# A change to a kernel

A Trainium2 kernel in Tile. Each change is traced through the code before it is run; then its result is given, and at the end why.

## The inputs

From the reference program:

~~~python
kernel_name = 'mk_conv_preact_d4_conv_nhwc96_7db3f0'
~~~

The reference program's inputs, by name, type and shape:

~~~text
x: float32 [8, 48, 48, 96]
L0_conv_in_proj_w: float32 [384, 96]
L0_conv_conv_w: float32 [192, 1, 3, 3]
L0_conv_conv_b: float32 [192]
L0_conv_x_proj_weight: float32 [4, 38, 192]
L0_conv_dt_projs_weight: float32 [4, 192, 6]
L0_conv_dt_projs_bias: float32 [4, 192]
L0_conv_A_logs: float32 [768, 16]
L0_conv_Ds: float32 [768]
L0_conv_out_norm_w: float32 [192]
L0_conv_out_norm_b: float32 [192]
L0_conv_out_proj_w: float32 [96, 192]
L1_conv_W1: float32 [384, 96]
L1_conv_b1: float32 [384]
L1_conv_W2: float32 [96, 384]
L1_conv_b2: float32 [96]
L1_conv_coef: float32 [384, 3]
L2_conv_in_w: float32 [4, 96, 384]
L2_conv_conv_w: float32 [4, 192, 4]
L2_conv_conv_b: float32 [4, 192]
L2_conv_xproj_w: float32 [4, 192, 38]
L2_conv_dt_w: float32 [4, 6, 192]
L2_conv_dt_b: float32 [4, 192]
L2_conv_A_log: float32 [4, 192, 16]
L2_conv_Dp: float32 [4, 192]
L2_conv_outp_w: float32 [4, 192, 96]
L2_conv_out_w: float32 [384, 96]
L2_conv_out_b: float32 [96]
L3_conv_in_proj_w: float32 [384, 96]
L3_conv_conv_w: float32 [192, 1, 3, 3]
L3_conv_conv_b: float32 [192]
L3_conv_x_proj_w: float32 [4, 38, 192]
L3_conv_dt_projs_w: float32 [4, 192, 6]
L3_conv_dt_projs_b: float32 [4, 192]
L3_conv_A_logs: float32 [768, 16]
L3_conv_Ds: float32 [768]
L3_conv_ln_g: float32 [192]
L3_conv_ln_b: float32 [192]
L3_conv_out_proj_w: float32 [96, 192]
~~~

## The kernel

This version passes the check below. Parts that the changes do not touch are left out, as marked.

~~~python
from contextlib import ExitStack
import numpy as np
import concourse.bass as bass
import concourse.tile as tile
from concourse import mybir
from concourse._compat import with_exitstack
F32 = mybir.dt.float32
AF = mybir.ActivationFunctionType
ALU = mybir.AluOpType
PSUM = bass.MemoryType.PSUM
DRAM = bass.MemoryType.DRAM
H, W, C = 48, 48, 96
L = H * W
DH = 96
NS = 16
NK = 4
R = 6
NBC = 2 * NS + R
P = 128
SEG = 48
BLKS = [(0, 10), (10, 10), (20, 10), (30, 10), (40, 8)]
BMAX = 480
NG = 8
UP = 96
# ... lines 25 to 27 left out
ON_POOL = (3,)
DIRS_SS = [(False, False), (True, False), (False, True), (True, True)]
DIRS_L2 = [(False, False), (False, True), (True, False), (True, True)]
def seq(t, col):
    if len(t.shape) == 2:
        return t.rearrange("p (h w) -> p w h" if col else "p (h w) -> p h w", w=W)
    return t.rearrange("p a (h w) -> p a w h" if col else "p a (h w) -> p a h w", w=W)
def rows(t, n):
    return t[:, :n].rearrange("p (r s) -> p r s", s=SEG)
class Block:
    def __init__(self, job, k, blk, first, last, rev):
        self.job, self.k, self.blk, self.first, self.last, self.rev = job, k, blk, first, last, rev
        self.r0, self.nr = BLKS[blk]
        self.n = self.nr * SEG
@with_exitstack
def vss_stack_kernel(ctx: ExitStack, tc: tile.TileContext, i: dict, out: bass.AP):
    nc = tc.nc
    nb = i["x"].shape[0]
    ctx.enter_context(tc.manual_schedule())
    const = ctx.enter_context(tc.tile_pool(name="const", bufs=1))
    dram = ctx.enter_context(tc.tile_pool(name="dram", bufs=1, space=DRAM))
    small = ctx.enter_context(tc.tile_pool(name="small", bufs=2))
    def images(name):
        return [dram.tile([C, L], F32, tag=f"{name}{b}", name=f"{name}{b}") for b in range(nb)]
    x1, x2, x3 = images("x1"), images("x2"), images("x3")
    def weights(pool, names):
        w = {}
        for name in names:
            shape = list(i[name].shape)
# ... lines 57 to 63 stand in the diff
    nc.gpsimd.memset(ones, 1.0 / (2 * DH))
    mean = const.tile([DH, DH], F32, tag="mean", name="mean")
    nc.gpsimd.memset(mean, 1.0 / (2 * DH))
    def negexp(a):
        nc.scalar.activation(a, a, AF.Exp)
        nc.scalar.mul(a, a, -1.0)
    def broadcast(pool, name):
        n = i[name].shape[1]
        t = pool.tile([DH, n], F32, tag=f"w_{name}", name=f"w_{name}")
        nc.sync.dma_start(t, i[name].to_broadcast([DH, n]))
        return t
    def group_norm(x, into, psum):
        st = small.tile([C, 6, nc.vector.BN_STATS_DIM], F32, tag="st", name="st")
        for n in range(6):
            nc.vector.bn_stats(st[:, n, :], x[:, 8 * n:8 * n + 8, :])
            if n % 2:
                yield
        mv = small.tile([C, 2], F32, tag="mv", name="mv")
        nc.vector.bn_aggr(mv, st)
        yield
        pm = psum()
        nc.tensor.matmul(pm[:C, :1], lhsT=wc["gmat"], rhs=mv[:, 0:1], start=True, stop=True)
        yield
        gm = small.tile([C, 1], F32, tag="gm", name="gm")
        nc.vector.tensor_copy(gm, pm[:C, :1])
        dev = small.tile([C, 1], F32, tag="dev", name="dev")
# ... lines 90 to 98 stand in the diff
        rs = small.tile([C, 1], F32, tag="rs", name="rs")
        nc.scalar.activation(rs, pv[:C, :1], AF.Sqrt, bias=eps5[:C])
        yield
        nc.vector.reciprocal(rs, rs)
        shift = small.tile([C, 1], F32, tag="shift", name="shift")
        nc.vector.scalar_tensor_tensor(shift, gm, -1.0, rs, ALU.mult, ALU.mult)
        yield
        for r0, nr in BLKS:
            nc.scalar.activation(into(r0, nr), x[:, r0:r0 + nr, :], AF.Identity, bias=shift, scale=rs)
            yield
    def scans(dirs, restart, a, pools, ps, stage1, diag, done, side):
# ... lines 110 to 130 stand in the diff
            o = pools["dbu"].tile([P, 3, BMAX], F32, tag="dbu", name="dbu")
# ... lines 132 to 146 stand in the diff
            da = ps("da", 3)
            das[t, g] = da
            nc.scalar.activation(da[:, :b.n], b.got[half][:, g, 0, :], AF.Exp, scale=a[:, b.k, ci:ci + 1])
        def scan(t, g):
            b, half, sg = groups[t]
            n = b.n
            ci = half * 12 + sg * 3 + g
            if g == 0:
                hs[t] = pools["h"].tile([P, 3, BMAX], F32, tag="h", name="h")
            init = 0.0 if b.first or restart else carry[:, ci:ci + 1]
            o, da, db = hs[t][:, g, :n], das.pop((t, g))[:, :n], dbus[t][:, g, :n]
            if b.rev:
                o, da, db = o[:, ::-1], da[:, ::-1], db[:, ::-1]
            nc.vector.tensor_tensor_scan(o, da, db, init, ALU.mult, ALU.add)
        def keep(t):
            b, half, sg = groups[t]
            if b.last or restart:
                return
            ci = half * 12 + sg * 3
            at = 0 if b.rev else b.n - 1
            nc.scalar.copy(carry[:, ci:ci + 3], hs[t][:, :, at])
        def make_hc(t):
# ... lines 169 to 180 stand in the diff
                nc.tensor.matmul(y[32 * g:32 * g + 32, :n], lhsT=wc["red"], rhs=hc[:, g, :n],
                                 start=(sg == 0), stop=(sg == 3 and diag is None))
            if sg == 3:
                if diag is not None:
                    nc.tensor.matmul(y[:DH, :n], lhsT=diag[:, b.k, half, :], rhs=b.ub[:, half, :n], start=False, stop=True)
                later.setdefault(at + 1, []).append(lambda: follow(b, half, at + 1))
# ... lines 187 to 253 stand in the diff
    def scan_pools(stack):
        def pool(name, bufs, **kw):
            return stack.enter_context(tc.tile_pool(name=name, bufs=bufs, **kw))
# ... lines 257 to 286 stand in the diff
        def pool(name, bufs, **kw):
            return stack.enter_context(tc.tile_pool(name=name, bufs=bufs, **kw))
        wt, big, zp, lnp, xio = pool("wt", 1), pool("big", 3), pool("z", 2), pool("ln", 2), pool("xio", 2)
        zdr = pool("zdr", 3, space=DRAM)
        w = weights(wt, [f"{l}_{n}" for n in ("in", "cb", "xp", "dtb", "a", "d", "nw", "nb", "out")])
        dtw = wt.tile([NBC, NK, 2, DH], F32, tag="dtw", name="dtw")
        nc.sync.dma_start(dtw[2 * NS:], i[f"{l}_dtw"])
        a = w[f"{l}_a"]
        negexp(a)
        dsum = wt.tile([DH, 2], F32, tag="dsum", name="dsum")
        nc.vector.tensor_reduce(dsum, w[f"{l}_d"], mybir.AxisListType.X, ALU.add)
        taps = broadcast(wt, f"{l}_cw").rearrange("p (t e) -> p t e", t=9)
        nc.vector.tensor_mul(taps, taps, w[f"{l}_in"][:, :2 * DH].unsqueeze(1).to_broadcast([DH, 9, 2 * DH]))
        wnb = wt.tile([DH, 2, C], F32, tag="wnb", name="wnb")
        for half in range(2):
            nc.scalar.activation(wnb[:, half, :], w[f"{l}_out"][:, half, :], AF.Identity, scale=w[f"{l}_nb"][:, half:half + 1])
        xpad = wt.tile([C, H + 2, W + 2], F32, tag="xpad", name="xpad")
        nc.gpsimd.memset(xpad, 0.0)
        us, yss, zs = {}, {}, {}
        def side_psum():
# ... lines 307 to 314 stand in the diff
            for r0, nr in BLKS:
                n = nr * SEG
                for half in range(2):
                    pu = side_psum()
                    for slot in range(7):
                        for tap in ((0, 1), (2, 3), (4,), (5,), (6,), (7,), (8,))[slot]:
                            dy, dx = tap // 3, tap % 3
                            nc.tensor.matmul(pu[:DH, :n], lhsT=taps[:, tap, half * DH:(half + 1) * DH],
# ... lines 323 to 329 stand in the diff
                    s = slice(r0 * W, r0 * W + n)
# ... lines 331 to 338 stand in the diff
            for r0, nr in BLKS:
                n = nr * SEG
                s = slice(r0 * W, r0 * W + n)
                pm = side_psum()
                for half in range(2):
                    nc.tensor.matmul(pm[:DH, :n], lhsT=mean, rhs=y[:, half, s], start=(half == 0), stop=(half == 1))
                yield
                yc = y[:, :, s]
                nc.vector.tensor_sub(yc, yc, pm[:DH, :n].unsqueeze(1).to_broadcast([DH, 2, n]))
                yield
                sq = lnp.tile([DH, 2, BMAX], F32, tag="sq", name="sq", bufs=1)
                nc.scalar.activation(sq[:, :, :n], yc, AF.Square)
                yield
                pv = side_psum()
                for c in range(n // CH):
                    for half in range(2):
                        nc.tensor.matmul(pv[:CH, c:c + 1], lhsT=sq[:, half, c * CH:(c + 1) * CH], rhs=ones,
                                         start=(half == 0), stop=(half == 1))
                yield
                nc.vector.tensor_copy(var[:, r0 * W // CH:(r0 * W + n) // CH], pv[:CH, :n // CH])
                yield
            nc.scalar.activation(var, var, AF.Sqrt, bias=eps5[:CH])
            yield
            nc.vector.reciprocal(var, var)
            yield
# ... lines 364 to 370 stand in the diff
                pr = side_psum()
                for c in range(n // CH):
                    at = r0 * W // CH + c
                    nc.tensor.matmul(pr[:DH, c * CH:(c + 1) * CH], lhsT=var[:, at:at + 1].to_broadcast([CH, DH]),
                                     rhs=wc["ident"], start=True, stop=True)
                yield
                for half in range(2):
                    nc.vector.scalar_tensor_tensor(y[:, half, s], y[:, half, s], w[f"{l}_nw"][:, half:half + 1], pr[:DH, :n],
                                                   ALU.mult, ALU.mult)
                yield
                nc.gpsimd.tensor_mul(y[:, :, s], y[:, :, s], z[:, :, :n])
                po = side_psum()
                for half in range(2):
                    nc.tensor.matmul(po[:C, :n], lhsT=wnb[:, half, :], rhs=z[:, half, :n], start=(half == 0), stop=False)
                yield
                for half in range(2):
                    nc.tensor.matmul(po[:C, :n], lhsT=w[f"{l}_out"][:, half, :], rhs=y[:, half, s],
                                     start=False, stop=(half == 1))
                yield
                nc.vector.tensor_add(xi[:, :n], xi[:, :n], po[:C, :n])
                nc.sync.dma_start(xout[b][:, s], xi[:, :n])
# ... lines 392 to 397 stand in the diff
                    yield
# ... lines 399 to 439 stand in the diff
                yss[b.job] = big.tile([DH, 2, L], F32, tag="big", name="ysum")
            ysum = yss[b.job][:, half]
            if b.k == 0:
                s = slice(b.r0 * W, b.r0 * W + n)
                nc.vector.scalar_tensor_tensor(ysum[:, s], us[b.job][:, half, s], dsum[:, half:half + 1], y[:DH, :n],
                                               ALU.mult, ALU.add)
            else:
                o = seq(ysum, dirs[b.k][0])[:, b.r0:b.r0 + b.nr, :]
# ... lines 448 to 453 stand in the diff
            pass
        scans(dirs, False, a, pools, ps, stage1, None, done, side)
        for _ in post(nb - 1):
            pass
        stack.close()
    def lines(xin, xout):
        stack = ExitStack()
# ... lines 461 to 481 stand in the diff
                    nc.tensor.matmul(p[:DH, :C], lhsT=wl["l2_outpt"][:, k, half, :], rhs=wl["l2_out"][:, k, :],
                                     start=True, stop=True)
                    nc.scalar.copy(wo[:, k, half, :], p[:DH, :C])
        pad = 3
        xpads = []
        for n in range(2):
            t = wt.tile([C, H + 2 * pad, W + 2 * pad], F32, tag=f"xpad{n}", name=f"xpad{n}")
# ... lines 489 to 501 stand in the diff
            if col:
                xp = xp.rearrange("p h w -> p w h")
# ... lines 504 to 552 stand in the diff
            n = b.n
            if half == 0:
                gated[b] = gp.tile([DH, 2, BMAX], F32, tag="gated", name="gated")
            nc.vector.tensor_mul(gated[b][:, half, :n], b.zb[:, half, :n], y[:DH, :n])
            if half == 0:
                return []
            got = {}
            def project():
                got["o"] = ps("s1", 2)
                t = gated.pop(b)
                for h in range(2):
                    nc.tensor.matmul(got["o"][:C, :n], lhsT=wo[:, b.k, h, :], rhs=t[:, h, :n], start=(h == 0), stop=(h == 1))
            def add():
                xv = seq(xs[b.job], dirs[b.k][0])[:, b.r0:b.r0 + b.nr, :]
                v = rows(got["o"][:C], n)
                if b.k == 0:
                    nc.vector.scalar_tensor_tensor(xv, v, w["l2_outb"], xv, ALU.add, ALU.add)
                else:
# ... lines 571 to 583 stand in the diff
        stack.close()
    def spectral(xin, xout):
        stack = ExitStack()
        def pool(name, bufs, **kw):
            return stack.enter_context(tc.tile_pool(name=name, bufs=bufs, **kw))
        wt, xpool, xnp, img, row, pp = (pool("wt", 1), pool("x", 2), pool("xn", 1), pool("img", 4), pool("row", 2),
                                        pool("ps", 1, space=PSUM))
        def ps(tag, bufs):
            return pp.tile([P, 512], F32, tag=tag, name=f"ps_{tag}", bufs=bufs)
        w = weights(wt, ("l1_w1", "l1_w1h", "l1_b1", "l1_w2", "l1_b2", "l1_coef", "upt", "downt"))
        coef, w2 = w["l1_coef"], w["l1_w2"]
        w2q = wt.tile([P, NM, C], F32, tag="w2q", name="w2q")
        w2l = wt.tile([P, NM, C], F32, tag="w2l", name="w2l")
        c01 = wt.tile([P, NM], F32, tag="c01", name="c01")
        nc.vector.tensor_mul(c01, coef[:, :, 1], w["l1_b1"])
        nc.vector.tensor_add(c01, c01, coef[:, :, 0])
        for m in range(NM):
            nc.vector.tensor_scalar(w2q[:, m, :], w2[:, m, :], coef[:, m, 2:3], None, ALU.mult)
            nc.vector.tensor_scalar(w2l[:, m, :], w2[:, m, :], coef[:, m, 1:2], None, ALU.mult)
        wlin = wt.tile([C, C], F32, tag="wlin", name="wlin")
        p = ps("a", 3)
        for m in range(NM):
            nc.tensor.matmul(p[:C, :C], lhsT=w["l1_w1h"][:, m, :], rhs=w2l[:, m, :], start=(m == 0), stop=(m == NM - 1))
        nc.scalar.copy(wlin, p[:C, :C])
        p = ps("a", 3)
        for m in range(NM):
            nc.tensor.matmul(p[:C, :1], lhsT=w2[:, m, :], rhs=c01[:, m:m + 1], start=(m == 0), stop=(m == NM - 1))
        bias = wt.tile([C, 1], F32, tag="bias", name="bias")
        nc.vector.tensor_add(bias, p[:C, :1], w["l1_b2"])
        def load(b):
            x = xpool.tile([C, L], F32, tag="x", name="x")
            nc.sync.dma_start(x, xin[b])
            return x
        nxt = load(0)
        for b in range(nb):
            x = nxt
            if b + 1 < nb:
                nxt = load(b + 1)
            xn = xnp.tile([C, L], F32, tag="xn", name="xn")
            for _ in group_norm(seq(x, False), lambda r0, nr: seq(xn, False)[:, r0:r0 + nr, :], lambda: ps("a", 3)):
                pass
            xr = seq(xn, False)
            xt = img.tile([H, W, C], F32, tag="img", name="xt")
            for w0 in range(0, W, 5):
                nw = min(5, W - w0)
                pt = ps("a", 3)
                for j in range(nw):
                    nc.tensor.transpose(pt[:H, j * C:(j + 1) * C], xr[:, :, w0 + j], wc["ident"])
                nc.scalar.copy(xt[:, w0:w0 + nw, :].rearrange("p a c -> p (a c)"), pt[:H, :nw * C])
            up = [img.tile([W, C, UP // 2], F32, tag="img", name=f"up{n}") for n in range(2)]
            for c0 in range(0, C, 5):
                ncs = min(5, C - c0)
                pu = ps("a", 3)
                for j in range(ncs):
                    nc.tensor.matmul(pu[:W, j * UP:(j + 1) * UP], lhsT=xt[:, :, c0 + j], rhs=w["upt"],
                                     start=True, stop=True)
                v = pu[:W, :ncs * UP].rearrange("p (c h) -> p c h", h=UP)
                nc.scalar.copy(up[0][:, c0:c0 + ncs, :], v[:, :, :UP // 2])
                nc.vector.tensor_copy(up[1][:, c0:c0 + ncs, :], v[:, :, UP // 2:])
# ... lines 643 to 645 left out
            def widen(n):
                h0, nh = rows5[n]
                px = ps("a", 3)
                for j in range(nh):
                    hh = h0 + j
                    nc.tensor.matmul(px[:C, j * UP:(j + 1) * UP], lhsT=up[hh // (UP // 2)][:, :, hh % (UP // 2)],
                                     rhs=w["upt"], start=True, stop=True)
                xus[n] = row.tile([C, 5 * UP], F32, tag="xu", name="xu")
                nc.vector.tensor_copy(xus[n][:, :nh * UP], px[:C, :nh * UP])
            def hidden(n):
                m5 = rows5[n][1] * UP
                hqs[n] = row.tile([P, NM, 5 * UP], F32, tag="hq", name="hq")
                for m in range(NM):
                    ph = ps("h", 3)
                    nc.tensor.matmul(ph[:, :m5], lhsT=w["l1_w1"][:, m * P:(m + 1) * P], rhs=xus[n][:, :m5],
                                     start=True, stop=True)
                    nc.scalar.activation(hqs[n][:, m, :m5], ph[:, :m5], AF.Square, bias=w["l1_b1"][:, m:m + 1])
            def narrow(n):
                h0, nh = rows5[n]
                xu, hq = xus.pop(n), hqs.pop(n)
                py = ps("y", 2)
# ... lines 667 to 675 left out
            last = len(rows5) - 1
            for n in range(-1, last + 2):
                if n + 1 <= last:
                    widen(n + 1)
                if 0 <= n <= last:
# ... lines 681 to 683 left out
            yh = img.tile([UP, C, W], F32, tag="img", name="yh")
            for c0 in range(0, C, 10):
                ncs = min(10, C - c0)
                pd = ps("a", 3)
                for j in range(ncs):
                    c = c0 + j
                    nc.tensor.matmul(pd[:UP, j * W:(j + 1) * W], lhsT=ym[c // (C // 2)][:, :, c % (C // 2)],
                                     rhs=w["downt"], start=True, stop=True)
                nc.scalar.copy(yh[:, c0:c0 + ncs, :].rearrange("p c w -> p (c w)"), pd[:UP, :ncs * W])
            for w0 in range(0, W, 10):
                nw = min(10, W - w0)
                po = ps("a", 3)
                for j in range(nw):
                    nc.tensor.matmul(po[:C, j * H:(j + 1) * H], lhsT=yh[:, :, w0 + j], rhs=w["downt"],
                                     start=True, stop=True)
                xv = seq(x, True)[:, w0:w0 + nw, :]
                nc.vector.scalar_tensor_tensor(xv, rows(po[:C], nw * H), bias, xv, ALU.add, ALU.add)
            nc.sync.dma_start(xout[b], x)
        stack.close()
    ss2d("l0", i["x"], x1)
    spectral(x1, x2)
    lines(x2, x3)
    ss2d("l3", x3, out)
def _halves(a):
    a = a.reshape(*a.shape[:-1], 2, DH)
# ... lines 709 to 717 stand in the diff
    f = np.arange(-lo, lo + 1)
    wave = np.cos(2 * np.pi * ((n[:, None] - n[None, :]) % UP)[..., None] * f / UP)
    up = 2.0 / UP * wave.sum(-1)[:, ::2]
    edge = np.where(np.abs(f) == lo, 0.5, 1.0)
    down = 1.0 / UP * (wave * edge).sum(-1)[::2, :]
    return np.float32(up.T), np.float32(down.T)
def _layouts(v):
    x = v["x"]
    d = {"x": x.transpose(0, 3, 1, 2).reshape(x.shape[0], C, L)}
    for l, p, names in (
        ("l0", "L0_conv_", ("x_proj_weight", "dt_projs_weight", "dt_projs_bias", "out_norm_w", "out_norm_b")),
        ("l3", "L3_conv_", ("x_proj_w", "dt_projs_w", "dt_projs_b", "ln_g", "ln_b")),
    ):
        xp, dtw, dtb, nw, nb = (v[p + n] for n in names)
        d[f"{l}_in"] = v[p + "in_proj_w"].T
        d[f"{l}_cw"] = v[p + "conv_w"].reshape(2 * DH, 9).T.reshape(1, -1)
        d[f"{l}_cb"] = _halves(v[p + "conv_b"])
        d[f"{l}_xp"] = _bc_first(xp.reshape(NK, NBC, 2, DH).transpose(3, 0, 2, 1))
        d[f"{l}_dtw"] = dtw.reshape(NK, 2, DH, R).transpose(3, 0, 1, 2)
        d[f"{l}_dtb"] = _halves(dtb)
        d[f"{l}_a"] = _per_chunk(v[p + "A_logs"])
        d[f"{l}_d"] = _halves(v[p + "Ds"].reshape(NK, 2 * DH)).transpose(0, 2, 1)
        d[f"{l}_nw"] = _halves(nw)
# ... lines 741 to 747 stand in the diff
    d["l2_dtw"] = v[p + "dt_w"].reshape(NK, R, 2, DH).transpose(1, 0, 2, 3)
    d["l2_dtb"] = _halves(v[p + "dt_b"])
    d["l2_a"] = _per_chunk(v[p + "A_log"])
    d["l2_d"] = _halves(v[p + "Dp"])
    d["l2_outpt"] = v[p + "outp_w"].reshape(NK, 2, DH, C).transpose(3, 0, 1, 2)
    d["l2_out"] = v[p + "out_w"].reshape(NK, C, C).transpose(1, 0, 2)
    d["l2_outb"] = v[p + "out_b"].reshape(C, 1)
    p = "L1_conv_"
    d["l1_w1"] = v[p + "W1"].T
    d["l1_w1h"] = v[p + "W1"].reshape(NM, P, C).transpose(1, 0, 2)
    d["l1_b1"] = v[p + "b1"].reshape(NM, P).T
    d["l1_w2"] = v[p + "W2"].T.reshape(NM, P, C).transpose(1, 0, 2)
    d["l1_b2"] = v[p + "b2"].reshape(C, 1)
    d["l1_coef"] = v[p + "coef"].reshape(NM, P, 3).transpose(1, 0, 2)
# ... lines 762 to 770 stand in the diff
    from concourse.bass_utils import run_bass_kernel_spmd
    arrays = {f"in_{k}_dram": a for k, a in _layouts({k: np.asarray(a) for k, a in inputs.items()}).items()}
    nc = bacc.Bacc("TRN2", target_bir_lowering=False, num_devices=1)
    ins = {k[3:-5]: nc.dram_tensor(k, a.shape, mybir.dt.from_np(a.dtype), kind="ExternalInput").ap()
           for k, a in arrays.items()}
    nb = arrays["in_x_dram"].shape[0]
    out = nc.dram_tensor("out_0_dram", (nb, C, L), F32, kind="ExternalOutput").ap()
    with tile.TileContext(nc) as tc:
        vss_stack_kernel(tc, ins, out)
    r = run_bass_kernel_spmd(nc, [arrays], core_ids=[0])
    y = r.results[0]["out_0_dram"]
    return np.ascontiguousarray(y.reshape(nb, C, H, W).transpose(0, 2, 3, 1))
~~~

## The check

Each version is built for the chip and then run in the instruction-level simulator with its race detector on. The run must end, and the outputs must be finite and agree with the reference within bounds. A version can fail by a data race, a semaphore race, a deadlock, NaN or inf, wrong values, a read of memory that it has not written, or a refusal by the build. The simulator fills memory that was never written with NaN and refuses most reads of bytes that still belong to an earlier tile. Tile gives a tile its slot at its first write; tiles of one tag take their slots in the order in which the code first writes them, while other ready work may be reordered; a deadlock over slots is found when the kernel is built. The race detector takes semaphore waits and drains, with what follows from them, as order. Queue order serves between TensorE's matmuls and transposes, except in the row-tile case below; on another engine it does not order a compute instruction's write after an earlier compute instruction's read, whatever the distance. It also counts as data races, when nothing orders them, two engines on one PSUM bank and 32-partition quadrant, reads included; two matmuls from different row tiles of one tiling mode into one bank and quadrant; and two Pool instructions in which different Q7 cores both read or both write the same 16 partitions, the cores being counted from each operand's start partition. A wait on an engine's compute instruction covers its earlier compute instructions. Most reads of SBUF or PSUM bytes last written under another tensor's name are refused, padding included.

## Change 1, to the kernel above

~~~diff
--- before.py
+++ after.py
@@ -57,7 +57,7 @@
             w[name] = pool.tile(shape, F32, tag=f"w_{name}", name=f"w_{name}")
             nc.sync.dma_start(w[name], i[name])
         return w
-    wc = weights(const, ("gmat", "ident", "red", "selb"))
+    wc = weights(const, ("gmat", "ident", "red"))
     eps5 = const.tile([P, 1], F32, tag="eps5", name="eps5")
     nc.gpsimd.memset(eps5, 1e-5)
     ones = const.tile([DH, 1], F32, tag="ones", name="ones")
@@ -90,9 +90,8 @@
         nc.vector.tensor_sub(dev, mv[:, 0:1], gm)
         nc.vector.tensor_mul(dev, dev, dev)
         nc.vector.tensor_add(dev, dev, mv[:, 1:2])
-        yield
-        yield
-        yield
+        for _ in range(7):
+            yield
         pv = psum()
         nc.tensor.matmul(pv[:C, :1], lhsT=wc["gmat"], rhs=dev, start=True, stop=True)
         yield
@@ -110,21 +109,26 @@
         blocks = [Block(job, k, blk, n == 0, n == len(BLKS) - 1, dirs[k][1])
                   for job in range(nb) for k in range(NK)
                   for n, blk in enumerate(range(len(BLKS))[::-1 if dirs[k][1] else 1])]
-        groups = [(b, half, sg) for b in blocks for half in range(2) for sg in range(4)]
+        groups = [(b, half, sg) for b in blocks for sg in range(4) for half in range(2)]
+        nt = len(groups)
         carry = pools["carry"].tile([P, 24], F32, tag="carry", name="carry")
-        dbus, das, hs, bps, bss, cs, ys = {}, {}, {}, {}, {}, {}, {}
+        dbus, das, hs, bps, bcs, ys = {}, {}, {}, {}, {}, {}
         later = {}
         def load_dd(b, half):
             t = pools["dd"].tile([P, 3 * 2 * BMAX], F32, tag="dd", name="dd")
-            for s in range(4):
-                nc.sync.dma_start(t[32 * s:32 * s + 32, :6 * b.n], b.dd[half])
+            nc.sync.dma_start(t[:, :6 * b.n], b.dd[half].unsqueeze(1).to_broadcast([32, 4, 6 * b.n]))
             b.got[half] = t[:, :6 * b.n].rearrange("p (g t n) -> p g t n", g=3, t=2)
-        def load_row(t, which, tag, bufs):
+        def load_bc(t):
             b, half, sg = groups[t]
-            r = pools["row"].tile([P, BMAX], F32, tag=tag, name=tag, bufs=bufs)
-            n0 = which * NS + 4 * sg
-            nc.sync.dma_start(r[:, :b.n], b.bcd[n0:n0 + 4, :b.n].unsqueeze(1).to_broadcast([4, 32, b.n]))
-            return r
+            r = pools["bc"].tile([P, 2, BMAX], F32, tag="bc", name="bc")
+            rows4 = b.bcd[8 * sg:8 * sg + 8, :].rearrange("(s w) n -> s (w n)", w=2)
+            nc.sync.dma_start(r.rearrange("p w n -> p (w n)"), rows4.unsqueeze(0).to_broadcast([32, 4, 2 * BMAX]))
+            bcs[t] = bcs[t + 1] = r
+        def copy_b(t):
+            b, half, sg = groups[t]
+            p = ps("b", 1)
+            nc.scalar.copy(p[:, :b.n], bcs[t][:, 0, :b.n])
+            bps[t] = bps[t + 1] = p
         def make_dbu(t):
             b, half, sg = groups[t]
             n = b.n
@@ -132,15 +136,9 @@
             dbus[t] = o
             du = b.got[half][:, :, 1, :]
             if sg in ON_POOL:
-                nc.gpsimd.tensor_mul(o[:, :, :n], du, bss.pop(t)[:, :n].unsqueeze(1).to_broadcast([P, 3, n]))
+                nc.gpsimd.tensor_mul(o[:, :, :n], du, bcs[t][:, 0, :n].unsqueeze(1).to_broadcast([P, 3, n]))
             else:
                 nc.vector.tensor_mul(o[:, :, :n], du, bps.pop(t)[:, :n].unsqueeze(1).to_broadcast([P, 3, n]))
-        def make_b(t):
-            b, half, sg = groups[t]
-            if sg in ON_POOL:
-                return
-            bps[t] = ps("b", 1)
-            nc.tensor.matmul(bps[t][:, :b.n], lhsT=wc["selb"][:, sg, :], rhs=b.bcl[:NS, :b.n], start=True, stop=True)
         def make_da(t, g):
             b, half, sg = groups[t]
             ci = half * 12 + sg * 3 + g
@@ -169,12 +167,12 @@
             b, half, sg = groups[t]
             n = b.n
             nc.gpsimd.tensor_mul(dbus[t][:, :, :n], hs.pop(t)[:, :, :n],
-                                 cs.pop(t)[:, :n].unsqueeze(1).to_broadcast([P, 3, n]))
+                                 bcs.pop(t)[:, 1, :n].unsqueeze(1).to_broadcast([P, 3, n]))
         def reduce(t, at):
             b, half, sg = groups[t]
             n = b.n
             if sg == 0:
-                ys[b, half] = ps("y", 1)
+                ys[b, half] = ps("y", 2)
             y = ys[b, half]
             hc = dbus.pop(t)
             for g in range(3):
@@ -187,67 +185,57 @@
         def follow(b, half, at):
             for n, step in done(b, half, ys.pop((b, half))):
                 later.setdefault(at + n, []).append(step)
-        def stage1_all(b):
+        def stage1_of(b):
             b.got = {}
-            for step in stage1(b):
+            sources(b, pools)
+            return stage1(b)
+        for b in blocks[:2]:
+            for step in stage1_of(b):
                 step()
-        for b in blocks[:2]:
-            stage1_all(b)
         for half in range(2):
             load_dd(blocks[0], half)
-        nt = len(groups)
-        for t in range(min(3, nt)):
-            cs[t] = load_row(t, 1, "c", 4)
-        make_b(0)
+        load_bc(0)
+        load_bc(2)
+        copy_b(0)
         make_dbu(0)
         for g in range(3):
             make_da(0, g)
-        make_b(1)
         steps, beside = [], None
         for t, (b, half, sg) in enumerate(groups):
-            slot = t % NG
+            slot, nblk = t % NG, t // NG
             if slot == 0:
-                nxt = blocks[t // NG + 2:t // NG + 3]
-                steps = []
-                if nxt:
-                    nxt[0].got = {}
-                    steps = stage1(nxt[0])
+                steps = stage1_of(blocks[nblk + 2]) if nblk + 2 < len(blocks) else []
                 if b.k == 0 and b.first:
                     beside = side(b.job)
-            if slot in (1, 5) and t // NG + 1 < len(blocks):
-                load_dd(blocks[t // NG + 1], slot // 4)
-            if t + 3 < nt:
-                cs[t + 3] = load_row(t + 3, 1, "c", 4)
-            for ahead in (t + 3,):
-                if ahead < nt and groups[ahead][2] in ON_POOL:
-                    bss[ahead] = load_row(ahead, 0, "bs", 2)
+            if slot in (2, 3) and nblk + 1 < len(blocks):
+                load_dd(blocks[nblk + 1], slot - 2)
+            if t % 2 and t + 3 < nt:
+                load_bc(t + 3)
             if t + 1 < nt and groups[t + 1][2] not in ON_POOL:
                 make_dbu(t + 1)
-            if t + 2 < nt:
-                make_b(t + 2)
-                if groups[t + 2][2] in ON_POOL:
-                    make_dbu(t + 2)
+            if t + 2 < nt and groups[t + 2][2] in ON_POOL:
+                make_dbu(t + 2)
             now = later.pop(t, [])
             for g in range(3):
                 scan(t, g)
                 if t + 1 < nt:
                     make_da(t + 1, g)
-                if g == 0:
+                if g == 0 and t % 2 == 0 and t + 2 < nt and groups[t + 2][2] not in ON_POOL:
+                    copy_b(t + 2)
+                if g == 1:
                     for step in now:
                         step()
             keep(t)
             make_hc(t)
-            if slot < len(steps):
-                steps[slot]()
-            next(beside, None)
             if t > 0:
                 reduce(t - 1, t)
-            if (slot == NG - 1) and b.k == NK - 1 and b.last:
+            next(beside, None)
+            for step in steps[slot:slot + 1] if slot < NG - 1 else steps[slot:]:
+                step()
+            if slot == NG - 1 and b.k == NK - 1 and b.last:
                 for _ in beside:
                     pass
         reduce(nt - 1, nt)
-        for t in sorted(later):
-            pass
         while later:
             for step in later.pop(min(later)):
                 step()
@@ -257,30 +245,22 @@
         ps = pool("ps", 1, space=PSUM)
         def psum(tag, bufs):
             return ps.tile([P, 512], F32, tag=tag, name=f"ps_{tag}", bufs=bufs)
-        pools = {"dd": pool("dd", 3), "row": pool("row", 1), "dbu": pool("dbu", 4), "h": pool("h", 3),
-                 "carry": pool("carry", 1), "dds": pool("dds", 1), "bcl": pool("bcl", 4),
+        pools = {"dd": pool("dd", 4), "bc": pool("bc", 3), "dbu": pool("dbu", 4), "h": pool("h", 3),
+                 "carry": pool("carry", 1), "dds": pool("dds", 1), "bcl": pool("bcl", 1),
                  "dr": pool("dr", 4, space=DRAM)}
         return pools, psum
     def sources(b, pools):
         b.dd = [pools["dr"].tile([32, 6 * b.n], F32, tag=f"dd{half}_{b.n}", name=f"dd{half}") for half in range(2)]
         b.bcd = pools["dr"].tile([2 * NS, BMAX], F32, tag="bcd", name="bcd")
-        b.bcl = pools["bcl"].tile([NBC, BMAX], F32, tag="bcl", name="bcl")
-        b.dds = {}
     def store_dd(b, half):
-        nc.sync.dma_start(b.dd[half].rearrange("j (g m) -> g j m", g=3), b.dds[half][:, :2 * b.n])
-    def delta_and_du(b, half, pools, pd, bias, u, far):
-        n = b.n
-        t = pools["dds"].tile([DH, 2 * BMAX], F32, tag=f"dds{half}", name="dds")
-        b.dds[half] = t
-        nc.scalar.activation(t[:, :n], pd[:DH, :n], AF.Softplus, bias=bias)
+        nc.sync.dma_start(b.dd[half].rearrange("j (g m) -> g j m", g=3), b.dds[:, half, :2 * b.n])
     def make_du(b, half, u, far):
         n = b.n
-        t = b.dds[half]
+        t = b.dds[:, half]
         nc.gpsimd.tensor_mul(rows(t[:, n:2 * n], n), rows(t, n), u)
         if far:
             at = SEG - 1 if b.rev else 0
             nc.gpsimd.memset(rows(t, n)[:, :, at:at + 1], FAR)
-        store_dd(b, half)
     def ss2d(l, xin, xout, b0=0):
         stack = ExitStack()
         pools, ps = scan_pools(stack)
@@ -307,8 +287,9 @@
             return ps("side", 1)
         def front(b):
             x = xpad[:, 1:1 + H, 1:1 + W]
-            nc.sync.dma_start(x, seq(xin[b], False))
             yield from group_norm(x, lambda r0, nr: xpad[:, 1 + r0:1 + r0 + nr, 1:1 + W], side_psum)
+        def load_x(b):
+            nc.sync.dma_start(xpad[:, 1:1 + H, 1:1 + W], seq(xin[b], False))
         def conv(b):
             us[b] = big.tile([DH, 2, L], F32, tag="big", name="u")
             zs[b] = zdr.tile([DH, 2, L], F32, tag="z", name="zd")
@@ -323,7 +304,7 @@
                                              rhs=xpad[:, r0 + dy:r0 + dy + nr, dx:dx + W],
                                              start=(tap == 0), stop=(tap == 8))
                         if slot == 6:
-                            pz = ps("s1", 2)
+                            pz = ps("s1", 1)
                             nc.tensor.matmul(pz[:DH, :n], lhsT=w[f"{l}_in"][:, (2 + half) * DH:(3 + half) * DH],
                                              rhs=xpad[:, 1 + r0:1 + r0 + nr, 1:1 + W], start=True, stop=True)
                         yield
@@ -331,8 +312,8 @@
                     nc.scalar.activation(us[b][:, half, s], pu[:DH, :n], AF.Silu, bias=w[f"{l}_cb"][:, half:half + 1])
                     z = zp.tile([DH, BMAX], F32, tag="z", name="z")
                     nc.scalar.activation(z[:, :n], pz[:DH, :n], AF.Silu)
+                    yield
                     nc.sync.dma_start(zs[b][:, half, s], z[:, :n])
-                    yield
         def post(b):
             y = yss[b]
             var = small.tile([CH, L // CH], F32, tag="var", name="var")
@@ -364,7 +345,7 @@
             for r0, nr in BLKS:
                 n = nr * SEG
                 s = slice(r0 * W, r0 * W + n)
-                z = lnp.tile([DH, 2, BMAX], F32, tag="zin", name="zin")
+                z = lnp.tile([DH, 2, BMAX], F32, tag="zin", name="zin", bufs=1)
                 nc.sync.dma_start(z[:, :, :n], zs[b][:, :, s])
                 xi = xio.tile([C, BMAX], F32, tag="xi", name="xi")
                 nc.sync.dma_start(xi[:, :n], xin[b][:, s])
@@ -392,6 +373,9 @@
                 yield
         def side(job):
             used = 0
+            more = job + 1 < nb
+            if more:
+                load_x(job + 1)
             if job > 0:
                 for _ in range(3):
                     used += 1
@@ -399,41 +383,51 @@
                 for _ in post(job - 1):
                     used += 1
                     yield
-            if job + 1 < nb:
+            if more:
                 for _ in front(job + 1):
                     used += 1
                     yield
-                while used < 10 * NG - 10:
-                    used += 1
-                    yield
-                while used % NG:
+                while used < 10 * NG:
                     used += 1
                     yield
                 yield from conv(job + 1)
         def stage1(b):
-            sources(b, pools)
             n = b.n
             u = seq(us[b.job], dirs[b.k][0])[:, :, b.r0:b.r0 + b.nr, :]
             got = {}
-            def bc():
-                got["p"] = ps("s1", 2)
+            def raw(half):
+                got["p"] = ps("s1", 1)
+                nc.tensor.matmul(got["p"][:DH, :n], lhsT=dtw[2 * NS:, b.k, half, :], rhs=b.bcl[2 * NS:, :n],
+                                 start=True, stop=True)
+            def biased(half):
+                nc.scalar.activation(b.dds[:, half, :n], got["p"][:DH, :n], AF.Identity,
+                                     bias=w[f"{l}_dtb"][:, b.k, half:half + 1])
+            def s0():
+                got["p"] = ps("s1", 1)
                 for half in range(2):
                     nc.tensor.matmul(got["p"][:NBC, :n], lhsT=w[f"{l}_xp"][:, b.k, half, :], rhs=u[:, half],
                                      start=(half == 0), stop=(half == 1))
-            def copy():
+            def s1():
+                b.bcl = pools["bcl"].tile([NBC, BMAX], F32, tag="bcl", name="bcl")
                 nc.scalar.copy(b.bcl[:, :n], got["p"][:NBC, :n])
+            def s2():
                 nc.sync.dma_start(b.bcd[:, :n], b.bcl[:2 * NS, :n])
-            def raw():
-                for half in range(2):
-                    got[half] = ps("s1", 2)
-                    nc.tensor.matmul(got[half][:DH, :n], lhsT=dtw[2 * NS:, b.k, half, :], rhs=b.bcl[2 * NS:, :n],
-                                     start=True, stop=True)
-            def soft():
-                for half in range(2):
-                    delta_and_du(b, half, pools, got[half], w[f"{l}_dtb"][:, b.k, half:half + 1], None, False)
-            def du(half):
-                return lambda: make_du(b, half, u[:, half], False)
-            return [bc, copy, raw, soft, du(0), du(1)]
+                raw(0)
+            def s3():
+                b.dds = pools["dds"].tile([DH, 2, 2 * BMAX], F32, tag="dds", name="dds")
+                biased(0)
+                raw(1)
+            def s4():
+                biased(1)
+                nc.scalar.activation(b.dds[:, :, :n], b.dds[:, :, :n], AF.Softplus)
+            def s5():
+                make_du(b, 0, u[:, 0], False)
+            def s6():
+                make_du(b, 1, u[:, 1], False)
+                store_dd(b, 0)
+            def s7():
+                store_dd(b, 1)
+            return [s0, s1, s2, s3, s4, s5, s6, s7]
         def done(b, half, y):
             n = b.n
             if b.job not in yss:
@@ -448,6 +442,7 @@
                 nc.vector.tensor_add(o, o, rows(y[:DH], n))
             return []
         dirs = DIRS_SS
+        load_x(0)
         for _ in front(0):
             pass
         for _ in conv(0):
@@ -461,21 +456,19 @@
         pools, ps = scan_pools(stack)
         def pool(name, bufs, **kw):
             return stack.enter_context(tc.tile_pool(name=name, bufs=bufs, **kw))
-        wt, xpool, up, gp = pool("wt", 1), pool("x", 2), pool("u", 3), pool("gated", 2)
-        w = weights(wt, [f"l2_{n}" for n in ("in", "cb", "xp", "dtb", "a", "d", "outb")])
+        wt, xpool, up, gp = pool("wt", 1), pool("x", 2), pool("u", 3), pool("gated", 1)
+        w = weights(wt, [f"l2_{n}" for n in ("inz", "cb", "xp", "dtb", "a", "d", "outb")])
         dtw = wt.tile([NBC, NK, 2, DH], F32, tag="dtw", name="dtw")
         nc.sync.dma_start(dtw[2 * NS:], i["l2_dtw"])
         a = w["l2_a"]
         negexp(a)
         taps = broadcast(wt, "l2_cw").rearrange("p (k t e) -> p k t e", k=NK, t=4)
-        for k in range(NK):
-            nc.vector.tensor_mul(taps[:, k], taps[:, k],
-                                 w["l2_in"][:, k, :2 * DH].unsqueeze(1).to_broadcast([DH, 4, 2 * DH]))
         diag = wt.tile([DH, NK, 2, DH], F32, tag="diag", name="diag")
         wo = wt.tile([DH, NK, 2, C], F32, tag="wo", name="wo")
         with tc.tile_pool(name="wtmp", bufs=1) as wtmp:
-            wl = weights(wtmp, ("l2_outpt", "l2_out"))
+            wl = weights(wtmp, ("l2_outpt", "l2_out", "l2_inu"))
             for k in range(NK):
+                nc.vector.tensor_mul(taps[:, k], taps[:, k], wl["l2_inu"][:, k].unsqueeze(1).to_broadcast([DH, 4, 2 * DH]))
                 for half in range(2):
                     nc.scalar.activation(diag[:, k, half, :], wc["ident"], AF.Identity, scale=w["l2_d"][:, k, half:half + 1])
                     p = ps("s1", 2)
@@ -489,13 +482,13 @@
             nc.gpsimd.memset(t, 0.0)
             xpads.append(t)
         xs = {}
-        def front(b):
+        def load_x(b):
             xs[b] = xpool.tile([C, L], F32, tag="x", name="x")
             nc.sync.dma_start(xs[b], xin[b])
+        def front(b):
             xp = xpads[b % 2]
-            yield from group_norm(seq(xs[b], False), lambda r0, nr: xp[:, pad + r0:pad + r0 + nr, pad:pad + W], lambda: ps("side", 1))
+            yield from group_norm(seq(xs[b], False), lambda r0, nr: xp[:, pad + r0:pad + r0 + nr, pad:pad + W], lambda: ps("s1", 2))
         def stage1(b):
-            sources(b, pools)
             n = b.n
             col, rev = dirs[b.k]
             xp = xpads[b.job % 2]
@@ -504,49 +497,50 @@
             got = {}
             def shifted(off):
                 return xp[:, pad + b.r0:pad + b.r0 + b.nr, pad + off:pad + off + SEG]
-            def conv(half):
-                got["u", half] = ps("s1", 2)
-                for tap in range(4):
-                    off = tap - 3 if not rev else 3 - tap
-                    nc.tensor.matmul(got["u", half][:DH, :n], lhsT=taps[:, b.k, tap, half * DH:(half + 1) * DH],
-                                     rhs=shifted(off), start=(tap == 0), stop=(tap == 3))
-            def gate(half):
-                got["z", half] = ps("side", 1)
-                nc.tensor.matmul(got["z", half][:DH, :n], lhsT=w["l2_in"][:, b.k, (2 + half) * DH:(3 + half) * DH],
-                                 rhs=shifted(0), start=True, stop=True)
             def s0():
-                conv(0)
+                for half in range(2):
+                    got["u", half] = ps("s1", 2)
+                    for tap in range(4):
+                        off = tap - 3 if not rev else 3 - tap
+                        nc.tensor.matmul(got["u", half][:DH, :n], lhsT=taps[:, b.k, tap, half * DH:(half + 1) * DH],
+                                         rhs=shifted(off), start=(tap == 0), stop=(tap == 3))
             def s1():
-                conv(1)
-                gate(0)
-            def s2():
                 b.ub = up.tile([DH, 2, BMAX], F32, tag="ub", name="ub")
-                b.zb = up.tile([DH, 2, BMAX], F32, tag="zb", name="zb")
                 for half in range(2):
                     nc.scalar.activation(b.ub[:, half, :n], got["u", half][:DH, :n], AF.Silu,
                                          bias=w["l2_cb"][:, b.k, half:half + 1])
-                nc.scalar.activation(b.zb[:, 0, :n], got["z", 0][:DH, :n], AF.Silu)
-            def s3():
+            def s2():
                 got["p"] = ps("s1", 2)
                 for half in range(2):
                     nc.tensor.matmul(got["p"][:NBC, :n], lhsT=w["l2_xp"][:, b.k, half, :], rhs=b.ub[:, half, :n],
                                      start=(half == 0), stop=(half == 1))
+            def s3():
+                b.bcl = pools["bcl"].tile([NBC, BMAX], F32, tag="bcl", name="bcl")
+                nc.scalar.copy(b.bcl[:, :n], got["p"][:NBC, :n])
             def s4():
-                nc.scalar.copy(b.bcl[:, :n], got["p"][:NBC, :n])
                 nc.sync.dma_start(b.bcd[:, :n], b.bcl[:2 * NS, :n])
-            def s5():
                 for half in range(2):
                     got[half] = ps("s1", 2)
                     nc.tensor.matmul(got[half][:DH, :n], lhsT=dtw[2 * NS:, b.k, half, :], rhs=b.bcl[2 * NS:, :n],
                                      start=True, stop=True)
-                gate(1)
+            def s5():
+                b.dds = pools["dds"].tile([DH, 2, 2 * BMAX], F32, tag="dds", name="dds")
+                for half in range(2):
+                    nc.scalar.activation(b.dds[:, half, :n], got[half][:DH, :n], AF.Softplus,
+                                         bias=w["l2_dtb"][:, b.k, half:half + 1])
+                for half in range(2):
+                    got["z", half] = ps("s1", 2)
+                    nc.tensor.matmul(got["z", half][:DH, :n], lhsT=w["l2_inz"][:, b.k, half * DH:(half + 1) * DH],
+                                     rhs=shifted(0), start=True, stop=True)
             def s6():
-                nc.scalar.activation(b.zb[:, 1, :n], got["z", 1][:DH, :n], AF.Silu)
-                for half in range(2):
-                    delta_and_du(b, half, pools, got[half], w["l2_dtb"][:, b.k, half:half + 1], None, True)
+                b.zb = up.tile([DH, 2, BMAX], F32, tag="zb", name="zb")
+                for half in range(2):
+                    nc.scalar.activation(b.zb[:, half, :n], got["z", half][:DH, :n], AF.Silu)
+                make_du(b, 0, rows(b.ub[:, 0], n), True)
             def s7():
-                for half in range(2):
-                    make_du(b, half, rows(b.ub[:, half], n), True)
+                make_du(b, 1, rows(b.ub[:, 1], n), True)
+                store_dd(b, 0)
+                store_dd(b, 1)
             return [s0, s1, s2, s3, s4, s5, s6, s7]
         gated = {}
         def done(b, half, y):
@@ -571,13 +565,17 @@
                     nc.vector.tensor_add(xv, xv, v)
                 if b.k == NK - 1 and b.last:
                     nc.sync.dma_start(xout[b.job], xs[b.job])
-            return [(2, project), (3, add)]
+            return [(1, project), (2, add)]
         def side(job):
             if job + 1 < nb:
-                for _ in range(4 * NG + 7):
+                for _ in range(NG):
+                    yield
+                load_x(job + 1)
+                for _ in range(3 * NG + 3):
                     yield
                 yield from front(job + 1)
         dirs = DIRS_L2
+        load_x(0)
         for _ in front(0):
             pass
         scans(dirs, True, a, pools, ps, stage1, diag, done, side)
@@ -709,9 +707,10 @@
     return np.moveaxis(a, -1, 0)
 def _per_chunk(a):
     a = a.reshape(NK, 2, 3, 32, 4, 4)
-    return a.transpose(5, 3, 0, 1, 4, 2).reshape(P, NK, 24)
+    return a.transpose(3, 5, 0, 1, 4, 2).reshape(P, NK, 24)
 def _bc_first(a):
-    return np.concatenate([a[..., R:], a[..., :R]], axis=-1)
+    bc = a[..., R:].reshape(*a.shape[:-1], 2, NS)
+    return np.concatenate([np.moveaxis(bc, -2, -1).reshape(*a.shape[:-1], 2 * NS), a[..., :R]], axis=-1)
 def _filters():
     n = np.arange(UP, dtype=np.float64)
     lo = UP // 4
@@ -741,7 +740,7 @@
         d[f"{l}_nb"] = _halves(nb)
         d[f"{l}_out"] = v[p + "out_proj_w"].reshape(C, 2, DH).transpose(2, 1, 0)
     p = "L2_conv_"
-    d["l2_in"] = v[p + "in_w"].transpose(1, 0, 2)
+    d["l2_inu"], d["l2_inz"] = np.split(v[p + "in_w"].transpose(1, 0, 2), 2, axis=-1)
     d["l2_cw"] = v[p + "conv_w"].transpose(0, 2, 1).reshape(1, -1)
     d["l2_cb"] = _halves(v[p + "conv_b"])
     d["l2_xp"] = _bc_first(v[p + "xproj_w"].reshape(NK, 2, DH, NBC).transpose(2, 0, 1, 3))
@@ -762,9 +761,7 @@
     d["upt"], d["downt"] = _filters()
     d["ident"] = np.eye(C, dtype=np.float32)
     d["gmat"] = np.kron(np.eye(32), np.full((3, 3), 1 / 3)).astype(np.float32)
-    d["red"] = np.tile(np.eye(32, dtype=np.float32), (4, 1))
-    n, sg, s = np.arange(NS), np.arange(4), np.repeat(np.arange(4), 32)
-    d["selb"] = (n[:, None, None] == 4 * sg[None, :, None] + s[None, None, :]).astype(np.float32)
+    d["red"] = np.repeat(np.eye(32, dtype=np.float32), 4, axis=0)
     return {k: np.ascontiguousarray(a) for k, a in d.items()}
 def kernel(**inputs):
     import concourse.bacc as bacc
~~~

### Trace

**Step 1, hunks in order.**
- `selb` leaves `const`. `group_norm` has 7 bare yields for 3.
- `scans`: groups run sg outer, half inner. One 4-way broadcast DMA fills `dd`. `load_bc` fills a `[P, 2, BMAX]` tile shared by two groups. `copy_b` fills PSUM tag `b` from ScalarE. `make_b` and `load_row` go.
- `y` gets 2 banks. Loop slots, `copy_b` places and step order change.
- Pools: `dd` 4, `bc` 3, `bcl` 1. `b.dds` becomes one `[DH, 2, 2*BMAX]` tile.
- `ss2d`: `load_x` is split off, `s1` has 1 bank, `zin` 1 buffer, stage 1 has eight steps, and `side` pads to 80.
- `lines`: `l2_in` is split, `gated` has 1 buffer, `side` is gone from PSUM, stage 1 and `side()` are retimed.
- Host: `_per_chunk`, `_bc_first`, `red` and the `l2_inu`/`l2_inz` split.

**Step 2, partition layout.** Does the new p = 4*j + s hold everywhere? `load_dd` uses `[32, 4, 6n]`, so p = 4j+s. `load_bc` broadcasts `[4, 960]` to `[32, 4, 960]`, the same order. `_per_chunk` transposes (3, 5, ...), j before s. `red` is `np.repeat(eye(32), 4, axis=0)`, row p to column p//4. These agree.

**Step 3, B and C rows.** `_bc_first` moves the pair axis last, so row 2*state+w, with w=0 for B and w=1 for C. Rows `8*sg : 8*sg+8` are states 4sg to 4sg+3. `copy_b` and the Pool product take index 0, `make_hc` index 1. The values are right.

**Step 4, `bcs` and `bc` slots.** Loads for t=0 and 2 precede the loop. t=1 loads 4 (third slot), t=3 loads 6 into the slot of 0, whose last reader `make_hc(1)` was emitted at t=1. t=5 loads 8, block 1. Pool `make_dbu(6)` at t=4 follows load 6 at t=3. At the end, `t + 3 < nt` stops the loads. No key is missing.

**Step 5, tag `b`, one bank.** At t=0: `make_dbu(1)` reads, then `copy_b(2)` writes after the first scan. t=4 skips since group 6 is on Pool. t=6 writes for 8, and `make_dbu(8)` comes at t=7. Each new first write follows both readers of the earlier tile. ScalarE may write fp32 to PSUM, and VectorE's product has only one PSUM input.

**Step 6, `dbu`, `y`, `dd`.** At t=5, dbu 4, 5, 6 and 7 are live before `reduce(4)`: four slots, four buffers. `reduce(6)` at t=7 puts `follow` at 8; `reduce(7)` at 8 puts it at 9. The next block's `y` tiles are first written at the ends of 9 and 10, after both reads. Two accumulation groups are open together, but in different banks. For `dd`, slots 2 and 3 reuse tiles whose last readers were in the previous block, so 4 suffice.

**Step 7, one `s1` bank in `ss2d`: can conv's `pz` cross a stage-1 tile?** Stage 1 writes at slot 0 (read at 1), 2 (read at 3), 3 (read at 4). `pz` is written at conv beat 6 and read at beat 7. Is conv aligned to slot 0? `group_norm` yields 3+1+1+7+1+1+1+5 = 20. `post` yields 25+2+25 = 52. With the leading 3 that is 75, below 80. Padding reaches 80 and conv starts at slot 0; 10 halves of 8 beats end at 159, the job's last group. The leftover z DMA is drained by `for _ in beside`. No crossing exists.

**Step 8, `s1` with 2 banks in `lines`.** Slot 0 takes two (read at 1); slot 2 takes `project` and `p`, both read at 3; slot 4 takes two, read at 5 before the two z tiles, read at 6. `front` starts at beat 35, so `pm` is at beat 39 (slot 7) and read at 40; `pv` at 47, read at 48 before step s0. Nothing is held across. PSUM totals: 3+1+2+1+1 = 8 and 3+1+2+2 = 8 banks.

**Step 9, other tiles.** `ub` of the previous block is last read by the diag matmul at the end of slot 0, and the new one is written at slot 1. `gated` lives from 8 to 10, next at 16. `xs` for job+1 is loaded at beat 8, after the last `add` at beat 3. `xpad` is reloaded after conv of that job ended. `bcl` and `dds` are each finished within their block.

**Step 10, space.** In `ss2d`: dd +11520, row to bc 0, bcl -5760, zin -3840, selb -2048, that is -128 bytes. In `lines`, gated -3840 stands for zin, again -128; `l2_inu` moves 3072 bytes to the temporary pool. No growth.

**Step 11, who writes what `load_bc` reads?** Writer: `nc.sync.dma_start(b.bcd[:, :n], b.bcl[:2 * NS, :n])`. Reader: `b.bcd[8 * sg:8 * sg + 8, :]` with `2 * BMAX` elements per state, so all 480 columns. For blocks 0 to 3, n = 480 and they match. Block 4 has `(40, 8)`, n = 384, so columns 384 to 479 of its `bcd` tile are never written. Likely these 96 columns still hold block 0's data. The old `load_row` read `:b.n` only.

**Step 12, does it matter?** In arithmetic it does not: `copy_b`, `make_dbu` and `make_hc` all cut at `:n`. But the DMA itself reads these bytes, and the check refuses most reads of SBUF or PSUM bytes belonging to an earlier tile, padding included. It is met at t = 29 with `load_bc(32)`, in the first `ss2d`, on every schedule. Whether the check follows DRAM tiles as it does SBUF is not shown in the printed lines.

**Step 13, weighing.** Orders, slots, banks and layouts close. The one fault found is the full-width read of `bcd` for the 384-column block, certain in the code and independent of schedule. The forecast is a refused read of stale bytes; the remaining doubt is that a DRAM scratch tile may escape the check, in which case the values come out right.

Verdict before the run: it reads memory that it has not written, or goes out of bounds (chance of passing: 40 in 100).

### Result

The version produced NaN or inf.

~~~text
NonfiniteError: bcd_811 has 24576 nan elements, 20%
~~~

## Trying a fix

Step 11 found it: the 96 columns past n = 384. One `load_bc` moves 32*4*960 = 122880 elements, and 32*4*2*96 = 24576 of them, the message's 20%, are NaN in `bcd_811`. Packing tile and transfer at `b.n` keeps the paired rows contiguous.

~~~diff
--- before.py
+++ after.py
@@ -121,8 +121,8 @@
         def load_bc(t):
             b, half, sg = groups[t]
-            r = pools["bc"].tile([P, 2, BMAX], F32, tag="bc", name="bc")
+            r = pools["bc"].tile([P, 2 * BMAX], F32, tag="bc", name="bc")
             rows4 = b.bcd[8 * sg:8 * sg + 8, :].rearrange("(s w) n -> s (w n)", w=2)
-            nc.sync.dma_start(r.rearrange("p w n -> p (w n)"), rows4.unsqueeze(0).to_broadcast([32, 4, 2 * BMAX]))
-            bcs[t] = bcs[t + 1] = r
+            nc.sync.dma_start(r[:, :2 * b.n], rows4.unsqueeze(0).to_broadcast([32, 4, 2 * b.n]))
+            bcs[t] = bcs[t + 1] = r[:, :2 * b.n].rearrange("p (w n) -> p w n", w=2)
         def copy_b(t):
             b, half, sg = groups[t]
@@ -252,5 +252,5 @@
     def sources(b, pools):
         b.dd = [pools["dr"].tile([32, 6 * b.n], F32, tag=f"dd{half}_{b.n}", name=f"dd{half}") for half in range(2)]
-        b.bcd = pools["dr"].tile([2 * NS, BMAX], F32, tag="bcd", name="bcd")
+        b.bcd = pools["dr"].tile([2 * NS, b.n], F32, tag=f"bcd_{b.n}", name="bcd")
     def store_dd(b, half):
         nc.sync.dma_start(b.dd[half].rearrange("j (g m) -> g j m", g=3), b.dds[:, half, :2 * b.n])
~~~

Every column of a `bcd` tile is now written by its store before `load_bc` reads it, and the B and C views hold exactly `b.n` columns each. The SBUF size and slot order stay; DRAM gains a second tag. The transfer has the same three dimensions as `load_dd`. The remaining risk is a race or a wrong value later in the run that the NaN stop hid. Chance of passing: 80 in 100.

The patched version passed the check.

The run confirms the cure: the padding columns no longer exist, so no load can read them. It does not prove the other hunks one by one, and the patched version was not run on a chip. Nothing of the change is given up; DRAM holds a second tag. `load_bc` alone could be mended instead, with B and C moved separately at `:b.n`, for one more DMA per load; that form was not run.

## Why change 1 failed

The deciding rule comes from the stated check and the message: the simulator fills memory never written with NaN, and a nonfinite DMA source stops the run, whatever later code does with the bytes. Before the change, the slice in `load_row` kept every transfer within the written columns. A chip would not be harmed: the read stays inside the tile, and the padding never enters arithmetic. Only the checker objects (chip not run).

The trace in hindsight. Steps 11 and 12 decided it: right lines, right block, right 96 columns.

Step 11 is false in "these 96 columns still hold block 0's data": the message shows NaN there, which block 0's finite values would not give. Step 13's "a refused read of stale bytes" fails with it: the run stopped on a nonfinite DMA source.

Step 12 left open whether DRAM scratch is checked, and step 13 gave this as the remaining doubt; the result settles that a read of NaN from DRAM scratch is refused. Whether the rule on bytes of an earlier tile also covers DRAM is not shown. The patched version passed with the rest of the change in place, so the check found no second fault behind this one.

To carry over. When a change widens what a DMA reads, as from a slice of the valid length to whole rows, compare its width with what the producer writes for the shortest block, in DRAM scratch too, even if every later consumer slices the padding away.
